# A change to a kernel

A Trainium2 kernel in raw Bass. Each change is traced through the code before it is run; then its result is given, and at the end why.

## The inputs

From the reference program:

~~~python
kernel_name = 'mk_perceiver_d2_seqx_r4_52f1ef'
~~~

The reference program's inputs, by name, type and shape:

~~~text
x: float32 [8, 64, 256]
ctx_1024: float32 [8, 1024, 256]
mask_BxSxS2_bk0: bool [8, 64, 1024]
L0_xattn_Wq: float32 [256, 256]
L0_xattn_Wkv: float32 [512, 256]
L0_xattn_Wo: float32 [256, 256]
L0_xattn_nbias: float32 [1]
L0_attn_W_B: float32 [256, 256]
L0_attn_b_B: float32 [256]
L0_attn_W_C: float32 [256, 256]
L0_attn_b_C: float32 [256]
L0_attn_W_dt1: float32 [256, 64]
L0_attn_b_dt1: float32 [64]
L0_attn_W_dt2: float32 [64, 256]
L0_attn_b_dt2: float32 [256]
L0_attn_omega_base: float32 [256]
L0_attn_D: float32 [256]
L0_attn_W_out: float32 [256, 256]
L0_attn_b_out: float32 [256]
L0_ffn_q_w: float32 [256, 256]
L0_ffn_q_b: float32 [256]
L0_ffn_k_w: float32 [256, 128]
L0_ffn_k_b: float32 [128]
L0_ffn_v_w: float32 [256, 128]
L0_ffn_v_b: float32 [128]
L0_ffn_o_w: float32 [256, 256]
L0_ffn_o_b: float32 [256]
L0_ffn_router_w: float32 [256, 8]
L0_ffn_router_b: float32 [8]
L0_ffn_w1: float32 [8, 256, 512]
L0_ffn_b1: float32 [8, 512]
L0_ffn_w2: float32 [8, 512, 256]
L0_ffn_b2: float32 [8, 256]
L1_xattn_w_q: float32 [256, 1024]
L1_xattn_w_k: float32 [256, 1024]
L1_xattn_w_v: float32 [256, 1024]
L1_xattn_w_o: float32 [1024, 256]
L1_attn_Wq: float32 [256, 512]
L1_attn_bq: float32 [512]
L1_attn_Wk: float32 [256, 512]
L1_attn_bk: float32 [512]
L1_attn_Wv: float32 [256, 512]
L1_attn_bv: float32 [512]
L1_attn_Wo: float32 [512, 256]
L1_attn_bo: float32 [256]
L1_attn_alpha: float32 [8, 64]
L1_attn_aug_param: float32 [1, 8, 64]
L1_attn_ln_scale: float32 [256]
L1_attn_ln_bias: float32 [256]
L1_ffn_Wg: float32 [256, 8]
L1_ffn_bg: float32 [8]
L1_ffn_W1: float32 [8, 256, 1024]
L1_ffn_b1: float32 [8, 1024]
L1_ffn_W2: float32 [8, 1024, 256]
L1_ffn_b2: float32 [8, 256]
~~~

## The kernel

This version passes the check below. Parts that the changes do not touch are left out, as marked.

~~~python
import concourse.bass as bass
from concourse import mybir
from contextlib import ExitStack
F32 = mybir.dt.float32
F32R = mybir.dt.float32r
BF16 = mybir.dt.bfloat16
U8 = mybir.dt.uint8
ALU = mybir.AluOpType
ACT = mybir.ActivationFunctionType
AX = mybir.AxisListType.X
P = 128
B, T, D = 8, 64, 256
NT = B * T
TT = NT // P
DC = D // P
S = 1024
KT = S // P
E = 8
LN_EPS = 1e-5
MAGIC = 12582912.0
def bc(ap, axis, n):
    v = ap.unsqueeze(axis)
    shape = list(v.shape)
    shape[axis] = n
    return v.broadcast_to(shape)
# ... lines 26 to 35 left out
    def step(ins, wait=True):
        count[0] += 1
        ins.then_inc(sem, 1)
        if wait:
            engine.wait_ge(sem, count[0])
    return step
class Core:
# ... lines 43 to 45 left out
        self.xn = self.sb("xn", [P, TT, D])
        self.xnT = self.sb("xnT", [P, DC, NT])
        self.ident = self.sb("ident", [P, P])
        self.stats = self.sb("stats", [P, TT, 6])
        self.meanvar = self.sb("meanvar", [P, TT, 2])
        self.vareps = self.sb("vareps", [P, TT])
        self.std = self.sb("std", [P, TT])
        self.rstd = self.sb("rstd", [P, TT])
        self.newton = self.sb("newton", [P, TT])
        self.psum = ctx.enter_context(nc.psum_tensor("ps", [P, 4096], F32))
        self.ps = [self.psum[:, 1024 * i:1024 * i + 1024] for i in range(4)]
    def sb(self, name, shape, dt=F32, ctx=None):
        return (ctx or self.ctx).enter_context(self.nc.sbuf_tensor(name, shape, dt))
    def sem(self, name):
        s = self.nc.alloc_semaphore(name=name)
        self.sems.append(s)
        return s
# ... lines 63 to 65 left out
    def warm(self, bank, count):
        for _ in range(count):
            self.nc.tensor.matmul(self.bank(bank)[:, 0:P], self.ident[:], self.ident[:], start=True, stop=True)
    def bank(self, i):
        return self.ps[i // 2][:, 512 * (i % 2):512 * (i % 2) + 512]
class Norm:
    def __init__(self, core, tag):
        self.c = core
        self.var = core.sem(tag + "_ln_var")
        self.std = core.sem(tag + "_ln_std")
        self.xn = core.sem(tag + "_xn_ready")
        self.xnT_psum = core.sem(tag + "_xnT_psum")
        self.xnT = core.sem(tag + "_xnT_ready")
    def vector_stats(self, step, src, first=0):
        c, nc = self.c, self.c.nc
        for j in range(first, TT):
            step(nc.vector.bn_stats(c.stats[:, j, :], src[:, j, :]), j == TT - 1)
        for j in range(TT):
            step(nc.vector.bn_aggr(c.meanvar[:, j, :], c.stats[:, j, :]), j == TT - 1)
    def vector_norm(self, eng, step, src, dst, eps, ready, first=0):
# ... lines 86 to 92 left out
    def vector_rstd(self, eng, step):
        c, nc = self.c, self.c.nc
        eng.wait_ge(self.std, 1)
        step(nc.vector.reciprocal(c.rstd[:], c.std[:]))
        step(nc.vector.tensor_tensor(c.newton[:], c.rstd[:], c.rstd[:], ALU.mult))
        step(nc.vector.scalar_tensor_tensor(c.newton[:], c.newton[:], -0.5, c.vareps[:], ALU.mult, ALU.mult))
        step(nc.vector.scalar_tensor_tensor(c.rstd[:], c.newton[:], 1.5, c.rstd[:], ALU.add, ALU.mult))
    def vector(self, eng, step, first=0):
        c, nc = self.c, self.c.nc
        self.vector_norm(eng, step, c.x, c.xn, LN_EPS, self.xn, first)
        self.vector_transposed(eng)
# ... lines 104 to 107 left out
    def scalar_std(self, eng):
        c, nc = self.c, self.c.nc
        eng.wait_ge(self.var, 1)
        nc.scalar.activation(c.std[:], c.vareps[:], ACT.Sqrt).then_inc(self.std, 1)
    def scalar(self, eng):
        c, nc = self.c, self.c.nc
        self.scalar_std(eng)
        self.scalar_transposed(eng)
# ... lines 116 to 121 left out
    def tensor(self, eng, warm=12, between=0):
        c, nc = self.c, self.c.nc
        c.warm(7, warm)
        self.tensor_turn(eng)
        c.warm(7, between)
        eng.wait_ge(self.xnT, DC)
# ... lines 128 to 135 left out
def product3(nc, out, a, b, start, stop, skip=False):
    for n, (i, j) in enumerate(((0, 0), (0, 1), (1, 0))):
        last = nc.tensor.matmul(out, a[i], b[j], start=start and n == 0, stop=stop and n == 2,
                                skip_group_check=skip)
    return last
def xattn0(core, x_d, ctxT_d, maskT_d, wqT_d, wkvT_d, woT_d, nbias_d):
    nc = core.nc
    H, HD = 16, 16
    HC = P // HD
    RT, HR = 4, 2
# ... lines 146 to 149 left out
    with ExitStack() as ctx:
        sb = lambda name, shape, dt=F32: core.sb("a_" + name, shape, dt, ctx)
        sem = lambda name: core.sem("a_" + name)
# ... lines 153 to 176 left out
        x_in, wk_in, wv_in, w_in, const = sem("x_in"), sem("wk_in"), sem("wv_in"), sem("w_in"), sem("const")
# ... lines 178 to 187 left out
        o_ready, y_psum, x_out = sem("o_ready"), sem("y_psum"), sem("x_out")
        split_count = lambda b, c: 2 * DC + DC * (b - 1) + c + 1
        norm = Norm(core, "a")
        ident, x = core.ident, core.x
# ... lines 192 to 244 left out
        def _(act):
# ... lines 246 to 255 left out
            def queries(b):
                if b >= 2:
                    act.wait_ge(s_psum, KT * (b - 1))
                for g in range(HR):
                    A.activation(qd[b % 2][:, :, g, :], qT[:, :, b * T:(b + 1) * T], ACT.Copy,
                                 scale=pairmask[:, g:g + 1]).then_inc(qd_ready, 1)
# ... lines 262 to 281 left out
            def squares(n):
# ... lines 283 to 285 left out
                A.activation(pr[:, n % NP, :], u[:, n % NU, :], ACT.Square, bias=nb[:],
                             scale=HD ** -0.5).then_inc(p_ready, 1)
# ... lines 288 to 337 left out
        def _(dve):
# ... lines 339 to 345 left out
            def remainder_weights(i):
                cols = slice(D * i, D * i + D)
# ... lines 348 to 544 left out
def memory0(core, a):
# ... lines 546 to 550 left out
    with ExitStack() as ctx:
        sb = lambda name, shape, dt=F32: core.sb("b_" + name, shape, dt, ctx)
        sem = lambda name: core.sem("b_" + name)
# ... lines 554 to 557 left out
        tri, share, quarter, dummy = sb("tri", [P, P]), sb("share", [P, P]), sb("quarter", [P, 1]), sb("dummy", [P, 1])
# ... lines 559 to 561 left out
        shift = sb("shift", [P, len(factors)])
# ... lines 563 to 571 left out
        const, rows_ready, pool_step, dve_step = sem("const"), sem("rows_ready"), sem("pool_step"), sem("dve_step")
# ... lines 573 to 579 left out
        y_psum, base_ready, x_out = sem("y_psum"), sem("base_ready"), sem("x_out")
        norm = Norm(core, "b")
        x, xn, xnT = core.x, core.xn, core.xnT
# ... lines 583 to 619 left out
        def _(act):
# ... lines 621 to 627 left out
            for h in range(HALVES):
# ... lines 629 to 633 left out
                for i in range(len(factors)):
                    A.activation(part(square[i], h), part(ez, h), ACT.Square, bias=shift[:, i:i + 1],
                                 scale=gain).then_inc(square_ready, 1)
# ... lines 637 to 702 left out
        def _(pe):
# ... lines 704 to 706 left out
            def bias(bank, i):
# ... lines 708 to 775 left out
class Gate:
    def __init__(self, core, ctx, tag, top, scale):
        self.c, self.top, self.scale, self.tag = core, top, scale, tag
        sb = lambda name, shape: core.sb(tag + name, shape, F32, ctx)
        self.rw, self.rb = sb("_gate_w", [P, DC, E]), sb("_gate_b", [P, E])
        self.tri = sb("_gate_tri", [P, E, E])
# ... lines 782 to 784 left out
        self.rank = sb("_gate_rank", [P, TT, E])
        self.wT = sb("_gate_wT", [E, NT])
        sem = lambda name: core.sem(tag + "_gate_" + name)
        self.inn, self.const = sem("in"), sem("const")
# ... lines 789 to 798 left out
    def vector(self, dve, step):
        V = self.c.nc.vector
        p, w = self.p, self.w
        dve.wait_ge(self.const, 1)
        dve.wait_ge(self.inn, 32)
        dve.wait_ge(self.logits, 1)
        lg = self.c.bank(7)[:, 0:TT * E].rearrange("p (j e) -> p j e", e=E)
        step(V.tensor_tensor(p[:], lg, bc(self.rb[:], 1, TT), ALU.add))
        step(V.reduce_max(self.mx[:], p[:], AX))
        V.tensor_tensor(p[:], p[:], bc(self.mx[:], 2, E), ALU.subtract).then_inc(self.shifted, 1)
        dve.wait_ge(self.exp, 1)
        step(V.reduce_sum(self.sm[:], p[:], AX))
        step(V.reciprocal(self.sm[:], self.sm[:]))
        step(V.tensor_tensor(p[:], p[:], bc(self.sm[:], 2, E), ALU.mult))
        mine, other = bc(p[:], 3, E), bc(p[:], 2, E)
        step(V.tensor_tensor(self.gt[:], other, mine, ALU.is_gt))
        step(V.tensor_tensor(self.eq[:], other, mine, ALU.is_equal))
        merged = lambda v: v[:].rearrange("p j e f -> p j (e f)")
        step(V.tensor_tensor(merged(self.eq), merged(self.eq),
                             bc(self.tri[:].rearrange("p e f -> p (e f)"), 1, TT), ALU.mult))
        step(V.tensor_tensor(self.gt[:], self.gt[:], self.eq[:], ALU.add))
        step(V.reduce_sum(self.rank[:], self.gt[:], AX))
        last = V.scalar_tensor_tensor(w[:], self.rank[:], float(self.top), p[:], ALU.is_lt, ALU.mult)
        if self.top > 1:
            step(last)
            step(V.reduce_sum(self.sm[:], w[:], AX))
            step(V.tensor_scalar(self.sm[:], self.sm[:], 1e-8, None, ALU.add))
            step(V.reciprocal(self.sm[:], self.sm[:]))
            step(V.tensor_scalar(self.sm[:], self.sm[:], self.scale, None, ALU.mult))
            last = V.tensor_tensor(w[:], w[:], bc(self.sm[:], 2, E), ALU.mult)
        last.then_inc(self.weights, 1)
        dve.wait_ge(self.weights, 1)
    def scalar(self, act):
        A = self.c.nc.scalar
        act.wait_ge(self.shifted, 1)
        A.activation(self.p[:], self.p[:], ACT.Exp).then_inc(self.exp, 1)
# ... lines 835 to 842 left out
class Experts:
# ... lines 844 to 848 left out
        sb = lambda name, shape, dt=F32: core.sb(tag + name, shape, dt, ctx)
# ... lines 850 to 859 left out
        sem = lambda name: core.sem(tag + "_" + name)
# ... lines 861 to 872 left out
    def load(self, sp, e, i, w1_d, w2_d):
        rows = self.HF * P
        one = slice(e, e + 1) if isinstance(e, int) else bass.ds(e, 1)
# ... lines 876 to 922 left out
    def scalar(self, act, inT):
        A, NF = self.c.nc.scalar, self.NF
        def body(e):
            for f in range(NF):
                n = NF * e + f
                act.wait_ge(self.h_psum, n + 1)
                self.wait_slot(act, self.h_lo, e, f, self.RH)
                bias = self.b1[:, e, f:f + 1] if isinstance(e, int) else self.b1[:, bass.ds(e, 1), f]
                A.activation(self.h[:, f % self.RH, :], self.c.bank(f % 4), self.func,
                             bias=bias).then_inc(self.h_ready, 1)
                act.wait_ge(self.h_ready, n + 1)
                self.wait_slot(act, self.y, e, f, self.RG)
                A.copy(self.hp[0][:, f % self.RG, :], self.h[:, f % self.RH, :]).then_inc(self.h_hi, 1)
                if f < 2 and (not isinstance(e, int) or e > 0):
                    self.high(act, e, (1, 3)[f])
                if f >= NF - 2 and (not isinstance(e, int) or e < E - 1):
                    self.high(act, e + 1, (0, 2)[f - NF + 2])
        act.wait_ge(self.in_ready, self.in_count)
        A.copy(self.inp[0][:], inT[:]).then_inc(self.in_hi, 1)
        self.gate.scalar(act)
        act.wait_ge(self.b_in, 32)
        each(act, E, body)
        act.wait_ge(self.gate.wT_psum, 1)
        A.copy(self.gate.wT[:], self.c.bank(0)[0:E, :]).then_inc(self.gate.wT_ready, 1)
    def vector(self, dve, step, inT):
        V, x = self.c.nc.vector, self.c.x
        def low(e, f):
            dve.wait_ge(self.h_hi, self.NF * e + f + 1)
            V.tensor_tensor(self.hp[1][:, f % self.RG, :], self.h[:, f % self.RH, :],
                            self.hp[0][:, f % self.RG, :].bitcast(F32), ALU.subtract).then_inc(self.h_lo, 1)
        def accumulate(e):
            dve.wait_ge(self.y, self.NF * e + self.NF)
            wait_if_positive(dve, self.y_read, TT * e)
            for j in range(TT):
                weight = self.gate.w[:, j, e:e + 1] if isinstance(e, int) else self.gate.w[:, j, bass.ds(e, 1)]
                V.scalar_tensor_tensor(x[:, j, :], self.c.bank(4 + j)[:, 0:D], weight, x[:, j, :], ALU.mult,
                                       ALU.add).then_inc(self.y_read, 1)
        def body(e):
            for f in range(self.NF):
                if f == 1 and (not isinstance(e, int) or e > 0):
                    accumulate(e - 1)
                low(e, f)
        dve.wait_ge(self.in_hi, 1)
        V.tensor_tensor(self.inp[1][:], inT[:], self.inp[0][:].bitcast(F32), ALU.subtract).then_inc(self.in_lo, 1)
        self.gate.vector(dve, step)
        each(dve, E, body)
        dve.wait_ge(self.y_read, TT * (E - 1))
        for i in range(2):
            dve.wait_ge(self.bias_psum, i + 1)
            V.tensor_tensor(x[:, 2 * i:2 * i + 2, :], x[:, 2 * i:2 * i + 2, :],
                            self.c.bank(1 + i).rearrange("p (j d) -> p j d", d=D), ALU.add
                            ).then_inc(self.bias_read, 1)
        dve.wait_ge(self.bias_read, 2)
        for j in range(TT + 1):
            if j < TT:
                dve.wait_ge(self.y_tile, j + 1)
                V.scalar_tensor_tensor(x[:, j, :], self.c.bank(4 + j)[:, 0:D], self.gate.w[:, j, E - 1:E], x[:, j, :],
                                       ALU.mult, ALU.add).then_inc(self.x_done, 1)
            if j >= 1:
                dve.wait_ge(self.x_done, j)
                V.bn_stats(self.c.stats[:, j - 1, :], x[:, j - 1, :]).then_inc(self.x_stats, 1)
        dve.wait_ge(self.x_stats, TT)
# ... lines 985 to 1037 left out
        self.rw, self.rb, self.w1, self.b1, self.w2, self.b2 = weights
# ... lines 1039 to 1076 left out
def ffn0(core, a):
    nc = core.nc
    finished = core.retire_sems()
    H, HD = 16, 8
    HP = H // 2
    ROWS = 32
    HR = ROWS // HD
    NR = P // ROWS
    with ExitStack() as ctx:
        sem = lambda name: core.sem("c_" + name)
        mlaT = core.sb("c_mlaT", [P, DC, NT], F32, ctx)
        mlaT_ready = sem("mlaT_ready")
        mixture = Mixture(core, ctx, "d", 2, 4 * P, ACT.Gelu, 0.3, mlaT_ready,
                          [a["L0_ffn_" + n] for n in ("router_w", "router_b", "w1", "b1", "w2", "b2")])
        norm = Norm(core, "c")
        x, xn, xnT = core.x, core.xn, core.xnT
        with ExitStack() as inner:
# ... lines 1094 to 1106 left out
            const, pool_step, dve_step = sem("const"), sem("pool_step"), sem("dve_step")
# ... lines 1108 to 1148 left out
            def _(act):
# ... lines 1150 to 1155 left out
                A.activation(kT[:], core.bank(2), ACT.Identity, bias=bk[:]).then_inc(k_ready, 1)
                act.wait_ge(q_in, 32)
                act.wait_ge(q_psum, 1)
                A.activation(qT[:], core.bank(3), ACT.Identity, bias=bq[:]).then_inc(q_ready, 1)
# ... lines 1160 to 1163 left out
                def turned(j):
                    for half in range(2):
# ... lines 1166 to 1168 left out
                        A.copy(pT[:, j % 2, 512 * half:512 * half + 512], core.bank(4 + half)).then_inc(pT_ready, 1)
                def attended(j):
                    act.wait_ge(oT_psum, j + 1)
                    A.activation(aoT[:, j * P:(j + 1) * P], core.bank(7)[:, j * P:(j + 1) * P], ACT.Identity,
                                 bias=bv[:]).then_inc(oT_ready, 1)
                def projected(half):
                    cols = slice(NT // 2 * half, NT // 2 * half + NT // 2)
# ... lines 1176 to 1180 left out
                def values(b):
                    act.wait_ge(v_psum, b + 1)
                    for g in range(2):
                        half = slice(T * g, T * g + T)
                        A.copy(vd[half, 4 * b:4 * b + 4, :, g, 0:HD], vp(b)[half, :, :, g, :]).then_inc(vd_ready, 1)
# ... lines 1186 to 1230 left out
            def _(pe):
# ... lines 1232 to 1243 left out
                def scores(j):
# ... lines 1245 to 1247 left out
                    for second, tiles in enumerate((((0, 0), (0, 2), (1, 1), (1, 3)), ((0, 1), (0, 3), (1, 0), (1, 2)))):
                        if second == 1:
                            pe.wait_ge(s_first, NR * (j + 1))
                        for g, r in tiles:
                            b, rows = 2 * j + g, slice(ROWS * r, ROWS * r + ROWS)
                            cols = slice(HR * T * r, HR * T * r + HR * T)
# ... lines 1254 to 1281 left out
                def turn(j):
# ... lines 1283 to 1285 left out
                    t.transpose(core.bank(7)[:, j * P:(j + 1) * P], ao[:, j, :, :].rearrange("p h d -> p (h d)"),
                                core.ident[:]).then_inc(oT_psum, 1)
                def output(half):
                    pe.wait_ge(s_shifted, TT - 1)
                    pe.wait_ge(oT_ready, 2 * half + 2)
                    cols = slice(NT // 2 * half, NT // 2 * half + NT // 2)
# ... lines 1292 to 1323 left out
def xattn1(core, a, finished, early):
    nc = core.nc
    H, HD = 16, 64
    HP = H // 2
    NG = HP // 2
    x, xn, xnT = core.x, core.xn, core.xnT
    with ExitStack() as ctx:
        qc = core.sb("e_qc", [P, DC, B, H * T], F32, ctx)
        both = core.sb("e_raw", [P, DC * S + KT * D], F32, ctx)
# ... lines 1333 to 1337 left out
        HALF = HP // 2
        QD = 32
        KM = S // P
        qb = [core.sb("e_qb_" + n, [P, DC, H * T], F32R, ctx) for n in ("hi", "lo")]
        pr = [xn[:].rearrange("p j d -> p (j d)"), xnT[:].rearrange("p c n -> p (c n)")]
        negmax, total = core.sb("e_negmax", [P, HP], F32, ctx), core.sb("e_total", [P, HP], F32, ctx)
# ... lines 1344 to 1346 left out
        norm = Norm(core, "e")
# ... lines 1348 to 1355 left out
        def act_queries(b, half):
            cols = slice(HALF * P * half, HALF * P * (half + 1))
            nc.scalar.copy(qb[0][:, :, cols], queries_of(b, half)).then_inc(qb_hi, 1)
        def dve_queries(dve, b, half):
            cols = slice(HALF * P * half, HALF * P * (half + 1))
            dve.wait_ge(qb_hi, 2 * b + half + 3)
            nc.vector.tensor_tensor(qb[1][:, :, cols], queries_of(b, half), qb[0][:, :, cols].bitcast(F32),
                                    ALU.subtract).then_inc(qb_lo, 1)
        def pool_features(pool, b):
            hi, lo = cT[b % 2]
            for i in range(4):
                c, cols = i // 2, slice(S // 2 * (i % 2), S // 2 * (i % 2 + 1))
                pool.wait_ge(t_hi, 2 * b + c + 1)
                nc.gpsimd.tensor_tensor(lo[:, c, cols], rawT[:, c, cols], hi[:, c, cols].bitcast(F32),
                                        ALU.subtract).then_inc(t_lo, 1)
        def act_exponentials(act, b, p):
            act.wait_ge(max_ready, HP * b + p + 1)
            nc.scalar.activation(pr[p % NPR], core.ps[p % 2][:], ACT.Exp, bias=negmax[:, p:p + 1],
                                 accum_out=total[:, p:p + 1]).then_inc(exp_ready, 1)
# ... lines 1375 to 1378 left out
        def dve_divide(dve, b, p):
            n = HP * b + p
            dve.wait_ge(exp_ready, n + 1)
            nc.vector.reciprocal(total[:, p:p + 1], total[:, p:p + 1]).then_inc(recip, 1)
            dve.wait_ge(recip, n + 1)
            nc.vector.tensor_scalar(pr[p % NPR], pr[p % NPR], total[:, p:p + 1], None, ALU.mult).then_inc(p_ready, 1)
# ... lines 1385 to 1401 left out
        with ExitStack() as inner:
# ... lines 1403 to 1429 left out
            y_psum, x_out, x_stats = sem("y_psum"), sem("x_out"), sem("x_stats")
# ... lines 1431 to 1491 left out
            def _(pool):
                nc.clear_and_free_semaphores(finished)
                for i in range(4):
                    pool.wait_ge(wk_hi, i + 1)
                    ps = slice(2 * i, 2 * i + 2)
                    nc.gpsimd.tensor_tensor(wk2[1][:, ps, :], wk[:, ps, :], wk2[0][:, ps, :].bitcast(F32),
                                            ALU.subtract).then_inc(wk_lo, 1)
                pool_features(pool, 0)
                early.gpsimd()
                def keys(b, c):
                    for i in range(2):
                        ks, cols = slice(KM // 2 * i, KM // 2 * (i + 1)), slice(c * P, c * P + P)
                        pool.wait_ge(n_hi, 2 * b + c + 1)
                        nc.gpsimd.tensor_tensor(cN[1][:, ks, cols], raw[:, ks, cols], cN[0][:, ks, cols].bitcast(F32),
                                                ALU.subtract).then_inc(n_lo, 1)
# ... lines 1507 to 1515 left out
                nc.gpsimd.tensor_tensor(wo2[1], wo, wo2[0].bitcast(F32), ALU.subtract).then_inc(wo_lo, 1)
            @block.scalar
            def _(act):
                def features(b, c):
# ... lines 1520 to 1522 left out
                    nc.scalar.copy(cT[b % 2][0][:, c, :], rawT[:, c, :]).then_inc(t_hi, 1)
                def keys(b, c):
# ... lines 1525 to 1527 left out
                    cols = slice(c * P, c * P + P)
                    nc.scalar.copy(cN[0][:, :, cols], raw[:, :, cols]).then_inc(n_hi, 1)
# ... lines 1530 to 1533 left out
                def high(n):
                    act.wait_ge(pT_in[n % 2], 64 * (n // 2 + 1))
                    nc.scalar.copy(moved(pT_hi, n), moved(pT_lo, n).bitcast(F32)).then_inc(hi_ready, 1)
# ... lines 1537 to 1544 left out
                def attended(p):
                    act.wait_ge(v_psum, p + 1)
                    nc.scalar.copy(o2[0][:, p % 4, :], core.bank(p % 4)).then_inc(oT_act, 1)
                def query(p):
                    act.wait_ge(q_psum, p + 1)
                    nc.scalar.copy(q2[0][p // 4][:, p % 4, :], core.bank(2 + p % 2)).then_inc(q_hi, 1)
                def weights(i):
                    act.wait_ge(wk_in, 16)
                    ps = slice(2 * i, 2 * i + 2)
                    nc.scalar.copy(wk2[0][:, ps, :], wk[:, ps, :]).then_inc(wk_hi, 1)
# ... lines 1555 to 1558 left out
                def first_queries(i):
                    act.wait_ge(c_act, 4 * i + 4)
                    act.wait_ge(c_dve, 4 * i + 4)
                    nc.scalar.copy(qb[0][:, :, quarter(i)], qc[:, :, 0, quarter(i)]).then_inc(qb_hi, 1)
# ... lines 1563 to 1617 left out
                nc.scalar.copy(wo2[0], wo).then_inc(wo_hi, 1)
# ... lines 1619 to 1629 left out
            def _(dve):
# ... lines 1631 to 1636 left out
                def low(n):
                    dve.wait_ge(hi_ready, n + 1)
                    nc.vector.tensor_tensor(moved(pT_lo, n), moved(pT_lo, n).bitcast(F32), moved(pT_hi, n).bitcast(F32),
                                            ALU.subtract).then_inc(lo_dve, 1)
# ... lines 1641 to 1644 left out
                def query(p):
                    dve.wait_ge(q_hi, p + 1)
                    nc.vector.tensor_tensor(q2[1][p // 4][:, p % 4, :], core.bank(2 + p % 2),
                                            q2[0][p // 4][:, p % 4, :].bitcast(F32), ALU.subtract).then_inc(q_lo, 1)
# ... lines 1649 to 1652 left out
                def first_queries(i):
                    dve.wait_ge(qb_hi, i + 1)
                    nc.vector.tensor_tensor(qb[1][:, :, quarter(i)], qc[:, :, 0, quarter(i)],
                                            qb[0][:, :, quarter(i)].bitcast(F32), ALU.subtract).then_inc(qb_lo, 1)
# ... lines 1657 to 1707 left out
                for j in range(TT + 1):
                    if j < TT:
                        dve.wait_ge(y_psum, j + 1)
                        nc.vector.tensor_tensor(x[:, j, :], x[:, j, :], core.bank(4 + j)[:, 0:D], ALU.add
                                                ).then_inc(x_out, 1)
                    if j >= 1:
                        dve.wait_ge(x_out, j)
# ... lines 1715 to 1717 left out
            def _(pe):
# ... lines 1719 to 1742 left out
                def project(p, j):
                    cols = slice(j * P, j * P + P)
# ... lines 1745 to 1832 left out
def attn1(core, a, mixture, finished):
    nc = core.nc
    H, HD = 8, 64
# ... lines 1836 to 1838 left out
    x, xn, xnT = core.x, core.xn, core.xnT
    with ExitStack() as ctx:
        sb = lambda name, shape, dt=F32: core.sb("h_" + name, shape, dt, ctx)
        sem = lambda name: core.sem("h_" + name)
# ... lines 1843 to 1856 left out
        w_in, const, pool_step, dve_step = sem("w_in"), sem("const"), sem("pool_step"), sem("dve_step")
# ... lines 1858 to 1866 left out
        y_psum, x_out, rest_ready, x_stats = sem("y_psum"), sem("x_out"), sem("rest_ready"), sem("x_stats")
        last_ready = sem("last_ready")
        norm, norm2 = Norm(core, "h"), Norm(core, "i")
# ... lines 1870 to 1886 left out
        def _(pool):
# ... lines 1888 to 1909 left out
            pool.wait_ge(norm.xn, TT)
            g.tensor_tensor(x[:], x[:], bc(lnb[:], 1, TT), ALU.add).then_inc(x_biased, 1)
# ... lines 1912 to 1917 left out
        def _(act):
# ... lines 1919 to 1922 left out
            for c in range(HC):
                act.wait_ge(q_psum, c + 1)
                A.activation(q[:, c, :], core.bank(2 + c % 2), ACT.Identity, bias=bq[:, c:c + 1]).then_inc(q_ready, 1)
            for c in range(HC):
                act.wait_ge(q_ready, c + 1)
                A.activation(sig[:, c, :], q[:, c, :], ACT.Sigmoid, scale=aug[:, c:c + 1]).then_inc(sig_ready, 1)
            act.wait_ge(shifted, 1)
            A.activation(at[:], at[:], ACT.Exp, scale=HD ** -0.5).then_inc(exp_ready, 1)
            for c in range(HC):
                act.wait_ge(v_psum, c + 1)
                A.activation(v[:, c, :], core.bank(6 + c % 2), ACT.Identity, bias=bv[:, c:c + 1]).then_inc(v_ready, 1)
                if c == 0:
                    act.wait_ge(atT_psum, 1)
                    A.copy(atT[:], core.bank(1)[0:H, :]).then_inc(atT_ready, 1)
            norm2.scalar_std(act)
        @block.vector
        def _(dve):
# ... lines 1940 to 1951 left out
            lg = core.bank(0)[:, 0:TT * H].rearrange("p (j h) -> p j h", h=H)
            step(V.reduce_max(mx[:], lg, AX))
            V.tensor_tensor(at[:], lg, bc(mx[:], 2, H), ALU.subtract).then_inc(shifted, 1)
# ... lines 1955 to 1957 left out
            V.tensor_tensor(at[:], at[:], bc(sm[:], 2, H), ALU.mult).then_inc(at_ready, 1)
# ... lines 1959 to 1973 left out
            for j in range(TT):
                step(V.bn_aggr(core.meanvar[:, j, :], core.stats[:, j, :]), j == TT - 1)
            V.tensor_scalar(core.vareps[:], core.meanvar[:, :, 1], EPS, None, ALU.add).then_inc(norm2.var, 1)
            for j in range(TT):
                step(V.scalar_tensor_tensor(y[:, j, :], Y(j), core.meanvar[:, j, 0:1], lns[:], ALU.subtract, ALU.mult),
                     False)
            norm2.vector_rstd(dve, step)
            dve.wait_ge(x_biased, 1)
            for j in range(TT + 1):
                if j < TT:
                    V.scalar_tensor_tensor(x[:, j, :], y[:, j, :], core.rstd[:, j:j + 1], x[:, j, :], ALU.mult, ALU.add
                                           ).then_inc(x_out, 1)
                if j >= 1:
                    dve.wait_ge(x_out, j)
# ... lines 1988 to 1990 left out
        def _(pe):
            t = nc.tensor
            norm.tensor(pe, 10)
            def project(w, first_bank, done, read, start, end):
                for c in range(start, end):
                    if c >= 2:
                        pe.wait_ge(read, c - 1)
                    for i in range(DC):
                        last = t.matmul(core.bank(first_bank + c % 2), w[:, i, c * P:(c + 1) * P], xnT[:, i, :],
# ... lines 2000 to 2005 left out
            def sums(c):
                pe.wait_ge(prod_ready, c + 1)
                for j in range(TT):
                    last = t.matmul(core.bank(0)[:, j * H:(j + 1) * H], prod[:, c, j * P:(j + 1) * P], sel[:, c, :],
                                    start=c == j == 0, stop=c == HC - 1, skip_group_check=True)
# ... lines 2011 to 2022 left out
            for j in range(TT):
                last = t.transpose(core.bank(1)[0:H, j * P:(j + 1) * P], at[:, j, :], core.ident[:])
# ... lines 2025 to 2035 left out
            for j in range(TT):
                t.matmul(Y(j), share[:], bo[:], start=True, stop=False, skip_group_check=True)
            for c in range(HC):
                if c < HC - 1:
                    pe.wait_ge(o_ready, c + 1)
                else:
                    pe.wait_ge(last_ready, 1)
                for j in range(TT):
                    last = t.matmul(Y(j), prod[:, c, j * P:(j + 1) * P], wo[:, c, :], start=False, stop=c == HC - 1,
# ... lines 2045 to 2051 stand in the diff
    def __init__(self, core, tag, w1_d):
        self.c, self.w1_d = core, w1_d
        self.w1 = core.sb(tag + "_w1_0", [P, DC, 8 * P])
        self.zero = core.sb(tag + "_zero", [P, D])
        self.y_rows = core.nc.dram_tensor(tag + "_y_rows", (self.SLOTS, D), F32).ap()
        self.x_rows = core.nc.dram_tensor(tag + "_x_rows", (self.SLOTS, D), F32).ap()
        sem = lambda name: core.sem(tag + "_" + name)
# ... lines 2059 to 2061 left out
    def sync(self, sp):
# ... lines 2063 to 2065 left out
        sp.dma_start(self.y_rows[first:, :].rearrange("(i p) d -> p i d", p=P),
                     bc(self.zero[:], 1, self.DIRECT)).then_inc(self.zero_out, 16)
        sp.dma_start(self.x_rows[4 * P:, :].rearrange("(i p) d -> p i d", p=P),
                     bc(self.zero[:], 1, self.SLOTS // P - 4)).then_inc(self.zero_out, 16)
    ZEROS = 32
class Routed:
# ... lines 2072 to 2074 left out
    def __init__(self, core, ctx, tag, weights, norm, out_d, early):
        self.c, self.tag, self.norm, self.out_d, self.early = core, tag, norm, out_d, early
# ... lines 2077 to 2083 left out
        sb = lambda name, shape, dt=F32: core.sb(tag + name, shape, dt, ctx)
# ... lines 2085 to 2087 left out
        self.rw, self.rb = sb("_gate_w", [P, DC, E]), sb("_gate_b", [P, E])
# ... lines 2089 to 2092 left out
        self.tri, self.one = sb("_tri", [P, P], BF16), sb("_one", [P, P], BF16)
        self.eye, self.ones = sb("_eye", [P, P], BF16), sb("_ones", [P, P])
        sem = lambda name: core.sem(tag + "_" + name)
        self.gate_in, self.b_in, self.const = sem("gate_in"), sem("b_in"), sem("const")
# ... lines 2097 to 2100 left out
    def load_w1(self, sp, k, e):
        one = slice(e, e + 1) if isinstance(e, int) else bass.ds(e, 1)
        i = k % self.RING
        sp.dma_start(self.w1[i][:], self.w1_d[one, :, :].rearrange("o (c p) f -> (o p) c f", p=P)
                     ).then_inc(self.w1_in[i], 16)
    def load_w2(self, sp, k, e):
        one = slice(e, e + 1) if isinstance(e, int) else bass.ds(e, 1)
        i = k % self.RING
        sp.dma_start(self.w2[i][:], self.w2_d[one, :, :].rearrange("o (f p) d -> (o p) f d", p=P)
                     ).then_inc(self.w2_in[i], 16)
    def load_b1(self, sp, k, e):
        one = slice(e, e + 1) if isinstance(e, int) else bass.ds(e, 1)
        p, first = k // 2, self.BS * (k % 2)
        i = p % (self.RING // 2)
        if k == self.NB - 1:
            for half in range(2):
                cols = slice(self.F // 2 * half, self.F // 2 * (half + 1))
                sp.dma_start(self.b1[i][self.BS * half:self.BS * (half + 1), 0:self.F // 2],
                             self.b1_d[one, cols].rearrange("o f -> (o f)").partition_broadcast(self.BS)
# ... lines 2120 to 2126 left out
    def prepare_sync(self, sp):
        sp.dma_start(self.rw[:], self.rw_d.rearrange("(c p) e -> p c e", p=P)).then_inc(self.gate_in, 16)
        sp.dma_start(self.rb[:], self.rb_d.partition_broadcast(P)).then_inc(self.gate_in, 16)
# ... lines 2130 to 2135 left out
    CONSTANTS = 10
    def prepare_gpsimd(self, pool):
        g = self.c.nc.gpsimd
        step = stepper(pool, self.pool_step)
# ... lines 2140 to 2146 left out
        g.memset(self.one[:], 1.0).then_inc(self.const, 1)
        g.memset(self.ones[:], 1.0).then_inc(self.const, 1)
        step(g.memset(self.tri[:], 1.0))
        g.affine_select(out=self.tri[:], in_=self.tri[:], compare_op=ALU.is_gt, fill=0.0, base=0,
# ... lines 2151 to 2154 left out
        last = self.NP - 1
        pool.wait_ge(self.const, self.CONSTANTS - 1)
        g.iota(self.rows[self.BS:P, last:last + 1], [[0, 1]], base=P * last, channel_multiplier=1,
               **exact).then_inc(self.const, 1)
    def run(self):
        core, nc, norm, tag = self.c, self.c.nc, self.norm, self.tag
        x, xn, xnT = core.x, core.xn, core.xnT
# ... lines 2162 to 2166 left out
        with ExitStack() as ctx:
# ... lines 2168 to 2174 left out
            xs = [sb("_x_" + n, [P, TT, D], F32R) for n in ("hi", "lo")]
            lg, ex = sb("_lg", [P, TT, E]), sb("_ex", [P, TT, E])
            mx, sm, top = sb("_mx", [P, TT]), sb("_sm", [P, TT]), sb("_top", [P, TT])
            cand, best = sb("_cand", [P, TT, E]), sb("_best", [P, TT])
            mine = sb("_mine", [P, TT, E], BF16)
# ... lines 2180 to 2182 left out
            over, place = sb("_over", [P, TT, E]), sb("_place", [P, TT])
# ... lines 2184 to 2192 left out
            y = [[sb(f"_y{i}_{n}", [P, D], F32R) for n in ("hi", "lo")] for i in range(2)]
            whole = [xnT[:, i, 0:D] for i in range(2)]
            back, place32 = xn, sb("_place32", [P, TT], mybir.dt.uint32)
            early, VIA = self.early, NP - self.early.DIRECT
            place_ready, y_out, y_back = sem("place_ready"), [sem("y_out_even"), sem("y_out_odd")], [sem(f"y_back_{i}") for i in range(2)]
# ... lines 2198 to 2203 stand in the diff
            expert_ready, diag_ready = sem("expert_ready"), sem("diag_ready")
            row_psum, row_ready = sem("row_psum"), sem("row_ready")
            perm_ready, permT_ready = sem("perm_ready"), sem("permT_ready")
            g_psum, xg_ready, h_psum, h_biased = sem("g_psum"), sem("xg_ready"), sem("h_psum"), sem("h_biased")
            h_ready, hT_psum, hT_ready, y_psum = sem("h_ready"), sem("hT_psum"), sem("hT_ready"), sem("y_psum")
            y_hi, y_lo, placed = sem("y_hi"), sem("y_lo"), sem("placed")
            x_out, stored, x_via = sem("x_out"), sem("stored"), sem("x_via")
            gather_bank, y_bank, route_bank = core.bank(0), core.bank(1), core.bank(7)
            h_bank = lambda n: core.bank(2 + n % 2)
            hT_bank = lambda n: core.bank(4 if n % 2 == 0 else 7)
            acc = lambda j: core.bank(5 + j // 2)[:, D * (j % 2):D * (j % 2) + D]
            block = ctx.enter_context(nc.Block())
            @block.sync
            def _(sp):
                def reload(p, experts):
                    sp.wait_ge(h_psum, 2 * (p - RP + 1))
# ... lines 2220 to 2239 left out
                for i in range(2):
                    sp.wait_ge(x_out, 2 * i + 2)
                    sp.dma_start(rows[:, 2 * i:2 * i + 2, :], x[:, 2 * i:2 * i + 2, :]).then_inc(stored, 16)
                sp.wait_ge(stored, 32)
            @block.gpsimd
# ... lines 2245 to 2250 stand in the diff
                for j in range(TT):
                    g.indirect_dma_start(early.x_rows, rows(j), xn[:, j, :], None).then_inc(x_put, 16)
                pool.wait_ge(x_put, 16 * TT)
                pool.wait_ge(g_psum, 1)
                for i in range(2):
# ... lines 2256 to 2260 left out
                for i in range(2):
                    pool.wait_ge(y_out[i], 16 * VIA // 2)
                pool.wait_ge(xs_lo, 1)
                for j in range(TT):
                    g.indirect_dma_start(back[:, j, :], None, early.y_rows, rows(j)).then_inc(y_back[j // 2], 16)
# ... lines 2266 to 2272 stand in the diff
                A.activation(ex[:], lg[:], ACT.Exp).then_inc(exped, 1)
                act.wait_ge(mineT_psum, 1)
                A.copy(mineT[:], y_bank[0:E, :]).then_inc(mineT_ready, 1)
                act.wait_ge(row_psum, 1)
                A.copy(slotrow[:], route_bank).then_inc(row_ready, 1)
                def turned(n):
# ... lines 2279 to 2281 left out
                    A.copy(hT[n % 2][:], hT_bank(n).rearrange("p (f n) -> p f n", f=4)).then_inc(hT_ready, 1)
                def high(p):
                    act.wait_ge(y_psum, min(2 * p + 2, NCH))
                    if p < VIA:
                        if p >= 2:
                            act.wait_ge(y_out[p % 2], 16 * (p // 2))
                        A.copy(whole[p % 2], y_bank[:, 0:D]).then_inc(y_hi, 1)
# ... lines 2289 to 2291 left out
                    A.copy(y[p % 2][0][:], y_bank[:, 0:D]).then_inc(y_hi, 1)
# ... lines 2293 to 2297 left out
                        high(p - 1)
                    for n in steps(p):
                        turned(n)
                high(NP - 1)
            @block.vector
# ... lines 2303 to 2316 stand in the diff
                step(V.scalar_tensor_tensor(cand[:], lg[:], 0.0, bc(self.order[:], 1, TT), ALU.is_ge, ALU.mult))
# ... lines 2318 to 2330 stand in the diff
                step(V.tensor_tensor(over[:], over[:], mine[:], ALU.mult))
                step(V.reduce_sum(place[:], over[:], AX))
                step(V.tensor_scalar(best[:], best[:], float(BS), float(E * BS), ALU.mult, ALU.add))
                step(V.tensor_tensor(slot[:], best[:], place[:], ALU.add))
                def gathered(g):
                    dve.wait_ge(g_psum, g + 1)
                    if g >= 2:
                        dve.wait_ge(h_psum, 4 * (g - 1))
                    V.tensor_copy(xg[g % 2][:], gather_bank.rearrange("p (c n) -> p c n", c=DC)).then_inc(xg_ready, 1)
# ... lines 2340 to 2349 left out
                for j in range(TT):
                    V.tensor_scalar(diag[:, j, :], core.ident[:], slot[:, j:j + 1], None,
                                    ALU.mult).then_inc(diag_ready, 1)
                V.tensor_copy(place32[:], slot[:]).then_inc(place_ready, 1)
                step(V.tensor_tensor(before[:], bc(last_x[:], 1, EXTRA), bc(self.index[:], 2, E), ALU.is_le))
# ... lines 2355 to 2375 left out
                def low(p):
                    dve.wait_ge(y_hi, p + 1)
                    V.tensor_tensor(y[p % 2][1][:], y_bank[:, 0:D], y[p % 2][0][:].bitcast(F32), ALU.subtract
# ... lines 2379 to 2391 left out
                                           ALU.add).then_inc(x_via, 1)
                dve.wait_ge(x_via, TT)
                dve.wait_ge(placed, NP - VIA)
                for j in range(TT):
                    V.scalar_tensor_tensor(x[:, j, :], acc(j), top[:, j:j + 1], x[:, j, :], ALU.mult,
                                           ALU.add).then_inc(x_out, 1)
# ... lines 2398 to 2424 stand in the diff
                        pe.wait_ge(xg_ready, g)
                    for c in range(DC):
                        for j in range(TT):
                            for i in range(2):
                                last = t.matmul(gather_bank[:, 2 * P * c:2 * P * c + 2 * P],
                                                xs[i][:, j, c * P:(c + 1) * P], perm[g][:, j, :],
                                                start=j == 0 and i == 0, stop=j == TT - 1 and i == 1)
                    last.then_inc(g_psum, 1)
                def gather_rows(g):
                    pe.wait_ge(x_in[g - 2], 16)
                    pe.wait_ge(xg_ready, g)
                    for c in range(DC):
                        for i in range(2):
                            last = t.transpose(gather_bank[:, 2 * P * c + P * i:2 * P * c + P * i + P],
                                               xr[g - 2][:, i, c * P:(c + 1) * P], core.ident[:])
# ... lines 2440 to 2456 left out
                def turn(n):
# ... lines 2458 to 2462 left out
                    for f in range(4):
                        last = t.transpose(hT_bank(n)[:, P * f:P * f + P], h[n % 2][:, f * P:(f + 1) * P], core.ident[:])
                    last.then_inc(hT_psum, 1)
                def output(n):
# ... lines 2467 to 2475 left out
                    for f in range(4):
                        for side in range(2):
                            k, part = (2 * p, side) if alone(p) else (2 * p + side, i)
                            at = BS * side
                            last = t.matmul(y_bank[at:at + BS, 0:D], hT[n % 2][:, f, at:at + BS],
# ... lines 2481 to 2483 left out
                def scatter(k):
                    pe.wait_ge(permT_ready, k - VIA + 1)
                    pe.wait_ge(y_lo, k - VIA + 1)
                    for j in range(TT):
                        for i in range(2):
                            last = t.matmul(acc(j), permT[k % 2][:, j * P:(j + 1) * P], y[k % 2][i][:],
                                            start=k == VIA and i == 0 and j % 2 == 0, stop=k == NP - 1 and i == 1,
                                            skip_group_check=True)
                    last.then_inc(placed, 1)
                pe.wait_ge(xs_lo, 1)
# ... lines 2494 to 2516 left out
                for j in range(TT):
                    t.matmul(acc(j), mineT[:, j * P:(j + 1) * P], self.b2[:], start=False, stop=False,
                             skip_group_check=True)
                scatter(NP - 1)
def attn1_ffn1(core, a, out, early, finished):
    with ExitStack() as ctx:
        norm = Norm(core, "j")
        mixture = Routed(core, ctx, "k", [a["L1_ffn_" + n] for n in ("Wg", "bg", "W1", "b1", "W2", "b2")], norm, out,
# ... lines 2525 to 2529 left out
        core = Core(nc, ctx)
# ... lines 2531 to 2569 left out
~~~

## The check

Each version is built for the chip and then run in the instruction-level simulator with its race detector on. The run must end, and the outputs must be finite and agree with the reference within bounds. A version can fail by a data race, a semaphore race, a deadlock, NaN or inf, wrong values, a read of memory that it has not written, or a refusal by the build. The simulator fills memory that was never written with NaN and refuses most reads of bytes that still belong to an earlier tile. The race detector takes semaphore waits and drains, with what follows from them, as order. Queue order serves between TensorE's matmuls and transposes, except in the row-tile case below; on another engine it does not order a compute instruction's write after an earlier compute instruction's read, whatever the distance. It also counts as data races, when nothing orders them, two engines on one PSUM bank and 32-partition quadrant, reads included; two matmuls from different row tiles of one tiling mode into one bank and quadrant; and two Pool instructions in which different Q7 cores both read or both write the same 16 partitions, the cores being counted from each operand's start partition. A wait on an engine's compute instruction covers its earlier compute instructions. Most reads of SBUF or PSUM bytes last written under another tensor's name are refused, padding included.

## Change 1, to the kernel above

~~~diff
--- before.py
+++ after.py
@@ -2045,7 +2045,12 @@
                                     skip_group_check=True)
                     if c == HC - 1:
                         last.then_inc(y_psum, 1)
-            core.warm(2, 19)
+            core.warm(2, 18)
+            for j in range(TT):
+                pe.wait_ge(x_out, j + 1)
+                for k in range(DC):
+                    last = t.transpose(core.bank(4 + k)[:, j * P:(j + 1) * P], x[:, j, k * P:(k + 1) * P], core.ident[:])
+                last.then_inc(mixture.norm.xnT_psum, 1)
 class Ahead:
     SLOTS = 8 * P
     DIRECT = 2
@@ -2198,6 +2203,8 @@
             xr = [xnT[:, :, D:NT], sb("_xr", [P, 2, D])[:]]
             x_put, x_in = sem("x_put"), [sem(f"x_in_{i}") for i in range(2)]
             dve_step = sem("dve_step")
+            shift = sb("_shift", [P, TT])
+            shift_ready, colsum, totals = sem("shift_ready"), sem("colsum"), sem("totals")
             xs_hi, xs_lo = sem("xs_hi"), sem("xs_lo")
             logits, shifted, exped, mine_ready = sem("logits"), sem("shifted"), sem("exped"), sem("mine_ready")
             counts, mineT_psum, mineT_ready = sem("counts"), sem("mineT_psum"), sem("mineT_ready")
@@ -2245,6 +2252,8 @@
             def _(pool):
                 g = nc.gpsimd
                 rows = lambda j: bass.IndirectOffsetOnAxis(ap=place32[:, j:j + 1], axis=0)
+                pool.wait_ge(xs_hi, 1)
+                g.tensor_tensor(xs[1][:], xn[:], xs[0][:].bitcast(F32), ALU.subtract).then_inc(xs_lo, 1)
                 pool.wait_ge(place_ready, 1)
                 pool.wait_ge(early.zero_out, early.ZEROS)
                 pool.wait_ge(norm.xn, TT)
@@ -2266,7 +2275,14 @@
             @block.scalar
             def _(act):
                 A = nc.scalar
-                norm.scalar(act)
+                act.wait_ge(norm.xnT_psum, TT)
+                A.copy(xnT[:, 0, :], core.bank(4)).then_inc(norm.xnT, 1)
+                norm.scalar_std(act)
+                A.copy(xnT[:, 1, :], core.bank(5)).then_inc(norm.xnT, 1)
+                act.wait_ge(shift_ready, 1)
+                for j in range(TT):
+                    A.activation(xn[:, j, :], x[:, j, :], ACT.Identity, bias=shift[:, j:j + 1],
+                                 scale=core.rstd[:, j:j + 1]).then_inc(norm.xn, 1)
                 act.wait_ge(norm.xn, TT)
                 A.copy(xs[0][:], xn[:]).then_inc(xs_hi, 1)
                 act.wait_ge(shifted, 1)
@@ -2303,14 +2319,20 @@
             def _(dve):
                 V = nc.vector
                 step = stepper(dve, dve_step)
-                norm.vector(dve, step, TT)
-                dve.wait_ge(xs_hi, 1)
-                V.tensor_tensor(xs[1][:], xn[:], xs[0][:].bitcast(F32), ALU.subtract).then_inc(xs_lo, 1)
+                by_expert = lambda cols: route_bank[:, cols].rearrange("p (j e) -> p j e", e=E)
+                norm.vector_stats(step, x, TT)
+                mean = core.meanvar[:, :, 0]
+                V.tensor_scalar(core.vareps[:], core.meanvar[:, :, 1], LN_EPS, None, ALU.add).then_inc(norm.var, 1)
+                dve.wait_ge(colsum, 1)
+                step(V.tensor_tensor(over[:], bc(route_bank[:, 72:72 + E], 1, TT), bc(mean, 2, E), ALU.mult))
+                norm.vector_rstd(dve, step)
+                V.scalar_tensor_tensor(shift[:], mean, -1.0, core.rstd[:], ALU.mult, ALU.mult).then_inc(shift_ready, 1)
                 dve.wait_ge(self.const, self.CONSTANTS)
                 dve.wait_ge(self.gate_in, 32)
                 dve.wait_ge(logits, 1)
-                by_expert = lambda cols: route_bank[:, cols].rearrange("p (j e) -> p j e", e=E)
-                step(V.tensor_tensor(lg[:], by_expert(slice(0, TT * E)), bc(self.rb[:], 1, TT), ALU.add))
+                step(V.tensor_tensor(lg[:], by_expert(slice(0, TT * E)), over[:], ALU.subtract))
+                step(V.tensor_tensor(lg[:], lg[:], bc(core.rstd[:], 2, E), ALU.mult))
+                step(V.tensor_tensor(lg[:], lg[:], bc(self.rb[:], 1, TT), ALU.add))
                 step(V.reduce_max(mx[:], lg[:], AX))
                 V.tensor_tensor(lg[:], lg[:], bc(mx[:], 2, E), ALU.subtract).then_inc(shifted, 1)
                 dve.wait_ge(shifted, 1)
@@ -2318,13 +2340,14 @@
                 step(V.tensor_reduce(best[:], cand[:], AX, ALU.min))
                 V.tensor_tensor(mine[:], bc(self.order[:], 1, TT), bc(best[:], 2, E),
                                 ALU.is_equal).then_inc(mine_ready, 1)
-                dve.wait_ge(counts, 1)
+                dve.wait_ge(totals, 1)
                 rank, total = by_expert(slice(32, 64)), route_bank[:, 64:64 + E]
                 step(V.tensor_tensor(more[:], bc(total, 2, EXTRA), bc(self.steps[:], 1, E), ALU.is_gt))
                 step(V.reduce_sum(extra[:], more[:], AX))
                 step(V.tensor_tensor_scan(last_x[:], self.ones[:, 0:E], extra[:], 0.0, ALU.mult, ALU.add))
                 step(V.tensor_tensor(first_x[:], last_x[:], extra[:], ALU.subtract))
                 step(V.scalar_tensor_tensor(jump[:], first_x[:], float(BS), self.first[:], ALU.mult, ALU.add))
+                dve.wait_ge(counts, 1)
                 step(V.scalar_tensor_tensor(over[:], rank, float(BS), bc(jump[:], 1, TT), ALU.is_ge, ALU.mult))
                 step(V.tensor_tensor(over[:], over[:], rank, ALU.add))
                 dve.wait_ge(mine_ready, 1)
@@ -2398,27 +2421,35 @@
             @block.tensor
             def _(pe):
                 t = nc.tensor
-                norm.tensor(pe, 8)
                 pe.wait_ge(self.gate_in, 32)
-                for j in range(TT):
-                    for c in range(DC):
+                pe.wait_ge(self.const, self.CONSTANTS)
+                for c in range(DC):
+                    last = t.matmul(route_bank[:, 72:72 + E], self.ones[:], self.rw[:, c, :], start=c == 0,
+                                    stop=c == DC - 1)
+                last.then_inc(colsum, 1)
+                core.warm(2, 2)
+                for c in range(DC):
+                    pe.wait_ge(norm.xnT, c + 1)
+                    for j in range(TT):
                         last = t.matmul(route_bank[:, j * E:(j + 1) * E], xnT[:, c, j * P:(j + 1) * P],
-                                        self.rw[:, c, :], start=c == 0, stop=c == DC - 1)
+                                        self.rw[:, c, :], start=c == j == 0, stop=c == DC - 1, skip_group_check=True)
                 last.then_inc(logits, 1)
-                pe.wait_ge(self.const, self.CONSTANTS)
+                core.warm(2, 6)
                 pe.wait_ge(mine_ready, 1)
-                for j in range(TT):
-                    for i in range(j + 1):
-                        t.matmul(route_bank[:, 32 + j * E:32 + (j + 1) * E], self.tri[:] if i == j else self.one[:],
-                                 mine[:, i, :], start=i == 0, stop=i == j)
                 for i in range(TT):
                     last = t.matmul(route_bank[:, 64:64 + E], self.one[:], mine[:, i, :], start=i == 0,
                                     stop=i == TT - 1)
-                last.then_inc(counts, 1)
+                last.then_inc(totals, 1)
+                for j in range(TT):
+                    for i in range(j + 1):
+                        last = t.matmul(route_bank[:, 32 + j * E:32 + (j + 1) * E], self.tri[:] if i == j else self.one[:],
+                                 mine[:, i, :], start=i == 0, stop=i == j)
+                        if i == j == TT - 1:
+                            last.then_inc(counts, 1)
                 for j in range(TT):
                     last = t.matmul(y_bank[0:E, j * P:(j + 1) * P], mine[:, j, :], self.eye[:], start=True, stop=True)
                 last.then_inc(mineT_psum, 1)
-                core.warm(2, 9)
+                core.warm(2, 14)
                 def gather(g):
                     pe.wait_ge(perm_ready, TT * (g + 1))
                     if g >= 1:
~~~

### Trace

1. The diff, in order.
 - attn1, PE tail: `core.warm(2, 18)`, then four trips of two transposes of `x` into banks 4 and 5, each after an `x_out` wait; `mixture.norm.xnT_psum` rises by 1 per trip.
 - Routed.run: new `_shift` [P, TT] and semaphores `shift_ready`, `colsum`, `totals`.
 - Pool: the `xs[1]` subtraction moves here, after `xs_hi`.
 - ACT: `norm.scalar` becomes two bank copies into `xnT`, a Sqrt, and four Identity activations into `xn`.
 - DVE: stats, `vareps`, a read of `route_bank[:, 72:80]`, rstd, `shift`, and a new logits formula.
 - DVE: `counts` splits into `totals` and a later `counts` wait.
 - PE: column sums, logits with one start, totals before ranks, new warm counts.

2. Attn1 transposes. Could banks 4 and 5 still be in use? DVE reads `Y(j)` into `y` before `norm2.vector_rstd`, whose steps wait on later DVE instructions, and `x_out` comes after that. A wait on an engine's compute instruction covers its earlier compute instructions, so even if `Y` sits in bank 4 or 5 its reads are finished. ACT's printed readers use banks 1, 2, 3, 6 and 7. For j = 0 PE waits for 1 and reads tile 0; for j = 3 it waits for 4 and reads tile 3. Columns are 0:128 up to 384:512, which fill one 2 KiB bank. No conflict follows here.

3. Handover to ACT. `xnT_psum` reaches TT = 4, and ACT waits for TT. `norm.tensor` is gone from this block, so nothing else raises it in the printed code. ACT copies bank 4 and then bank 5, taking `norm.xnT` to 1 and 2; PE waits for c + 1 = 1 and 2. This count is consistent.

4. Layer norm values. `shift` = -mean * rstd, and ACT forms rstd * x + shift, which is (x - mean) * rstd. `shift_ready` follows the final rstd step, which waits. `vector_stats` with first = 4 skips `bn_stats` and uses the stats that attn1 left. The mean is [P, 4] and broadcasts to [P, 4, 8], as `over` is. `norm.xn` rises four times, matching both the ACT and Pool waits for TT. The logits are rstd * (x·W - mean * colsum) + b, the same algebra as before.

5. Written bits in bank 7. Column sums go to 72:80. The logits matmul at c = j = 0 has start and clears the bits of the whole bank. For j = 1..3 at c = 0 the bits are clear, so they overwrite; at c = 1 they are set, so they add. The Trainium skill's PSUM page says that the clear touches bits and not data, so the sums at 72:80 survive. Values hold.

6. Is the column-sum read ordered against the logits writes? DVE:
 `dve.wait_ge(colsum, 1)`
 `step(V.tensor_tensor(over[:], bc(route_bank[:, 72:72 + E], 1, TT), ...))`
 PE raises `colsum`, runs two warm matmuls on bank 2, does `pe.wait_ge(norm.xnT, 1)` and writes `route_bank[:, 0:8]`. `route_bank` is `core.bank(7)` for both. The first `norm.xnT` increment is ACT's copy of bank 4, whose only wait is `xnT_psum`, raised in attn1. The second comes behind `scalar_std`, which waits on `norm.var`, and DVE raises that before it waits for `colsum`. So no wait puts the DVE read before either round of PE writes. Both cover all 128 partitions of bank 7. The columns are disjoint, but the Trainium skill's PSUM page places the collision per bank and quadrant, whatever the address. This pair is unordered.

7. The totals split, the same question. PE writes 64:72, raises `totals`, and goes straight to the rank matmuls at 32:40, 40:48 (two), 48:56 (three) and 56:64 (four), raising `counts` only on the last of the ten. DVE waits for `totals` >= 1 and runs `more` with `total` = `route_bank[:, 64:72]` as input, before `dve.wait_ge(counts, 1)`. PE has no wait between `totals` and the ranks. The DVE read of bank 7 can therefore run during PE's writes of bank 7, in all four quadrants. The old code waited for `counts` after both groups, so it had this ordering. The split removes it, which is a second unordered pair.

8. Pool subtraction. It reads `xn` and `xs[0]` after `xs_hi`, writes `xs[1]`, and touches only SBUF. PE waits for `xs_lo` before gathering. Pool then waits for `place_ready`, which hangs on DVE work that needs nothing from `xs_lo` in the printed lines. No cycle shows.

9. Operands and start-up. `self.ones` and `self.rw` are both F32; PE waits for `gate_in` 32 and `const` 10 before using them. The DVE column-sum product has one PSUM input. `shift` is fully written, by DVE, before ACT reads it. ACT reads `core.rstd[:, j:j + 1]`, legal as a per-partition scale. None of these is refused or unwritten.

10. Deadlock check. PE's `colsum` depends only on loads and constants, ACT's first copy on attn1, DVE's rstd on ACT's Sqrt, and that on `norm.var`, raised earlier. The chain ends.

11. Weighing. The values and counts appear sound, and no wait cycle is visible. Two bank-7 pairs stand without order: the column-sum read against the logits writes (met first), and the totals read against the rank writes. The race detector counts two engines on one bank and quadrant even at different columns. The forecast is a PSUM bank data race between VectorE and TensorE.

Verdict before the run: it fails with a data race (chance of passing: 4 in 100).

### Result

The version failed with a data race.

~~~text
PsumBankConflict: PSUM bank conflict (core 0): DVE READ(ps) and the earlier PE WRITE(ps) both use PSUM bank 7, partitions 0-31, and nothing orders them: the earlier instruction is PE instruction #5731 and engine DVE is only synchronized with PE instructions through #5725.
Prior Instruction I-11010 :  PE Matmult out=[dt.float32@ps_set+3608:[[4096, 128], [1, 8]]] in=[dt.float32@k_gate_w_set:[[16, 128], [1, 8]], dt.float32@xnT_set+384:[[1024, 128], [1, 128]]] start_tensor_calc=False stop_tensor_calc=False tile_size=(128, 128) tile_position=(0, 0) 
Current Instruction I-10837 : DVE TensorTensor wait:S[k_colsum]>=1 out=[dt.float32@k_over_set:[[32, 128], [1, 32]]] in=[dt.float32@ps_set+3656:[[4096, 128], [0, 4], [1, 8]], dt.float32@meanvar_set:[[8, 128], [2, 4], [0, 8]]] op=AluOpType.mult  update:S[k_dve_step]++1
~~~

## Trying a fix

Step 6 found this: DVE reads column sums at 3656 (bank 7, column 72), while PE #5731 writes logits at 3608 (column 24, c = 0, j = 3), beyond #5725. Step 7's totals read has the same slip. Both sums need a bank apart from route_bank; bank 3 is idle then.

~~~diff
--- before.py
+++ after.py
@@ -2217,4 +2217,5 @@
             x_out, stored, x_via = sem("x_out"), sem("stored"), sem("x_via")
             gather_bank, y_bank, route_bank = core.bank(0), core.bank(1), core.bank(7)
+            sums_bank = core.bank(3)
             h_bank = lambda n: core.bank(2 + n % 2)
             hT_bank = lambda n: core.bank(4 if n % 2 == 0 else 7)
@@ -2325,5 +2326,5 @@
                 V.tensor_scalar(core.vareps[:], core.meanvar[:, :, 1], LN_EPS, None, ALU.add).then_inc(norm.var, 1)
                 dve.wait_ge(colsum, 1)
-                step(V.tensor_tensor(over[:], bc(route_bank[:, 72:72 + E], 1, TT), bc(mean, 2, E), ALU.mult))
+                step(V.tensor_tensor(over[:], bc(sums_bank[:, 72:72 + E], 1, TT), bc(mean, 2, E), ALU.mult))
                 norm.vector_rstd(dve, step)
                 V.scalar_tensor_tensor(shift[:], mean, -1.0, core.rstd[:], ALU.mult, ALU.mult).then_inc(shift_ready, 1)
@@ -2342,5 +2343,5 @@
                                 ALU.is_equal).then_inc(mine_ready, 1)
                 dve.wait_ge(totals, 1)
-                rank, total = by_expert(slice(32, 64)), route_bank[:, 64:64 + E]
+                rank, total = by_expert(slice(32, 64)), sums_bank[:, 64:64 + E]
                 step(V.tensor_tensor(more[:], bc(total, 2, EXTRA), bc(self.steps[:], 1, E), ALU.is_gt))
                 step(V.reduce_sum(extra[:], more[:], AX))
@@ -2425,5 +2426,5 @@
                 pe.wait_ge(self.const, self.CONSTANTS)
                 for c in range(DC):
-                    last = t.matmul(route_bank[:, 72:72 + E], self.ones[:], self.rw[:, c, :], start=c == 0,
+                    last = t.matmul(sums_bank[:, 72:72 + E], self.ones[:], self.rw[:, c, :], start=c == 0,
                                     stop=c == DC - 1)
                 last.then_inc(colsum, 1)
@@ -2438,5 +2439,5 @@
                 pe.wait_ge(mine_ready, 1)
                 for i in range(TT):
-                    last = t.matmul(route_bank[:, 64:64 + E], self.one[:], mine[:, i, :], start=i == 0,
+                    last = t.matmul(sums_bank[:, 64:64 + E], self.one[:], mine[:, i, :], start=i == 0,
                                     stop=i == TT - 1)
                 last.then_inc(totals, 1)
~~~

Logits and ranks stay in bank 7, both sums in bank 3. PE writes the totals after mine_ready, which follows the column-sum read; h_bank's first use of bank 3 comes behind xg_ready, after the totals read. Attn1's bank 3 readers precede x_out. No semaphore count or space changes. A left-out use of bank 3 or a second fault hidden by this early stop is the remaining risk, and it looks small. Chance of passing: 88 in 100.

The patched version passed the check.

The pass confirms that the moves to bank 3 cure the reported fault and leave the check nothing to report; the patched version was not run on a chip. Both early signals stay, and no order is added. Step 7's pair moved in the same patch, so no run tested it alone. "Both sums need a bank apart" is too strong, since a PE wait would order them too. That bank 3 was idle rested partly on left-out lines.

## Why change 1 failed

The rule that decides is in the check and on the Trainium skill's PSUM page: two engines on one bank and quadrant conflict even at different columns, reads included.

Before the change there was no column-sum read, and DVE waited for `counts`, raised after the totals and ranks alike, before it read either. A chip would be harmed if the two accesses overlap in time: the page reports `PSUM_COLLISION`, status 1004 and wrong data in colliding reads.

The trace in hindsight. The forecast was right. Step 6 decided it: it named the pair, the bank, and why "no wait puts the DVE read before either round of PE writes". Step 7's second pair, `total` against ten rank matmuls, breaks the same rule, but the failing run stopped before it could be reported, and the patched version no longer has it. That first run reached the column-sum read without a deadlock and said nothing of the values. The patched version's pass bears out, for this check, the values argued in step 4, the logits' use of the written bits in step 5 and the absence of a deadlock in steps 8 and 10. It does not test step 5's point that the sums at 72:80 survive the clear, because the patch moved them out of bank 7; that point rests on the page's rule. Step 2 rested partly on left-out lines, the definition of `Y` among them, and step 4 on the unprinted production of the stats; the pass agrees with both.

To carry over. When a change signals one PSUM result early, check whether TensorE then writes any column of that bank and quadrant before a wait that depends on the other engine's read; disjoint columns do not separate them.
